# A change to a kernel

A Trainium2 kernel in raw Bass. Each change is traced through the code before it is run; then its result is given, and at the end why.

## The inputs

From the reference program:

~~~python
kernel_name = 'mk_adaln_ffn_d2_seqx_r4_9d24b6'
~~~

The reference program's inputs, by name, type and shape:

~~~text
x: float32 [128, 64, 1024]
itok_B_0_15: int32 [128]
itok_B_6_15: int32 [128]
L0_cond_weights: float32 [16, 64, 64]
L0_ffn_Wq: float32 [64, 1024]
L0_ffn_Wr: float32 [48, 64]
L0_ffn_aux_keys: float32 [256, 64]
L0_ffn_aux_values: float32 [256, 1024]
L0_ffn_Wvd: float32 [64, 1024]
L0_ffn_Wvu: float32 [1024, 64]
L0_ffn_Wu1: float32 [256, 1024]
L0_ffn_bu1: float32 [256]
L0_ffn_Wu2: float32 [1, 256]
L0_ffn_bu2: float32 [1]
L0_ffn_gate_w1: float32 []
L0_ffn_gate_bias: float32 []
L0_ffn_log_rel: float32 [256]
L1_cond_base_weight: float32 [1024, 1024]
L1_cond_base_bias: float32 [1024]
L1_cond_lora_A_w: float32 [32, 16, 1024]
L1_cond_lora_B_w: float32 [32, 1024, 16]
L1_ffn_W_base: float32 [1024, 1024]
L1_ffn_b_base: float32 [1024]
L1_ffn_enc0: float32 [32, 1024]
L1_ffn_enc1: float32 [8, 1024]
L1_ffn_coefs0: float32 [3, 1024, 32]
L1_ffn_coefs1: float32 [3, 1024, 8]
L1_ffn_mask0: bool [3, 1024, 32]
L1_ffn_mask1: bool [3, 1024, 8]
~~~

## The kernel

This version passes the check below. Parts that the changes do not touch are left out, as marked.

~~~python
from contextlib import ExitStack
import numpy as np
import concourse.bass as bass
from concourse import mybir
F32 = mybir.dt.float32
F32R = mybir.dt.float32r
I32 = mybir.dt.int32
U8 = mybir.dt.uint8
ALU = mybir.AluOpType
ACT = mybir.ActivationFunctionType
AX = mybir.AxisListType
P = 128
BATCH, CH, HID = 128, 64, 1024
NT = BATCH * CH // P
KC = HID // P
HALF = HID // 2
NCOND = 16
NLORA, RANK = 32, 16
NUNC = HID // 4
BOT = 64
RDIM = 48
NSLOT = 256
RENC = 40
# ... lines 24 to 28 left out
LBLK = NLORA * RANK // P
# ... lines 30 to 33 left out
VSLOTS = 5
PER = 5
TANH_C = 0.7978845608028654
def f(ap):
    return ap.bitcast(F32)
def product3(pe, out, a_hi, a_lo, b_hi, b_lo, start, stop, skip=False):
    pe.matmul(out, a_hi, b_hi, start=start, stop=False, skip_group_check=skip)
    pe.matmul(out, a_hi, b_lo, start=False, stop=False, skip_group_check=skip)
    return pe.matmul(out, a_lo, b_hi, start=False, stop=stop, skip_group_check=skip)
# ... lines 43 to 48 left out
def build(nc, t):
    with ExitStack() as top:
        def sem(name):
            return top.enter_context(nc.semaphore(name))
        def tile(stack, name, shape, dt=F32, side="left"):
            return stack.enter_context(nc.sbuf_tensor(name, shape, dt, side=side))
        t["w_kinds"] = nc.dram_tensor("w_kinds", (NCOND, CH, 4, CH), F32, kind="Internal").ap()
        t["wa_split"] = nc.dram_tensor("wa_split", (NLORA, P, 2, RANK), F32, kind="Internal").ap()
        t["bk_hi"] = nc.dram_tensor("bk_hi", (NLORA * RANK, HID), F32, kind="Internal").ap()
        t["bk_lo"] = nc.dram_tensor("bk_lo", (NLORA * RANK, HID), F32, kind="Internal").ap()
        pair = [top.enter_context(nc.psum_tensor(f"pair{n}", [P, HID], F32)) for n in range(4)]
# ... lines 60 to 74 left out
        with ExitStack() as folding:
# ... lines 76 to 81 left out
            v["x_loaded"] = [sem(f"v_x_loaded{r}") for r in range(VSLOTS)]
            v["w_loaded"] = [sem(f"v_w_loaded{r}") for r in range(VSLOTS)]
# ... lines 84 to 86 left out
            f_ = {"blk_raw": tile(folding, "blk_raw", [P, KC, P]), "bb": tile(folding, "bb", [P, KC])}
# ... lines 88 to 92 left out
            f_["m_hi"] = tile(top, "m_hi", [P, KC, HID], F32R, side="right")
            f_["m_lo"] = tile(top, "m_lo", [P, KC, HID], F32R, side="right")
# ... lines 95 to 123 left out
def var_load(sp, t, g, v, n, slot):
    x_off = sp.snap(n * (P * HID)) if not isinstance(n, int) else n * P * HID
    used = sp.snap(n - (VSLOTS - 1)) if not isinstance(n, int) else n - (VSLOTS - 1)
    ids = [sp.value_load(g["cond_ids"][:, bass.ds(n * 2 + b, 1)], min_val=0, max_val=NCOND - 1)
           for b in range(2)]
    offs = [sp.snap(i * (CH * 4 * CH)) for i in ids]
    if known_positive(used):
        sp.wait_ge(v["v_lo_ready"], used)
    sp.dma_start(v["v_x"][:, slot, :], bass.AP(t["x"].tensor, x_off, [[HID, P], [1, HID]])
                 ).then_inc(v["x_loaded"][slot], 16)
    if known_positive(used):
        sp.wait_ge(v["v_mm_done"], used)
    for b in range(2):
        src = bass.AP(t["w_kinds"].tensor, offs[b], [[4 * CH, CH], [CH, 2], [1, CH]])
        sp.dma_start(f(v["v_w"][b * CH:(b + 1) * CH, slot, :, b * CH:(b + 1) * CH]), src
                     ).then_inc(v["w_loaded"][slot], 16)
def var_hi(act, v, n, slot, s, turn):
    act.wait_ge(v["x_loaded"][slot], turn * 16)
    if known_positive(n - 1):
        act.wait_ge(v["v_mm_done"], n - 1)
    act.copy(v["v_hi"][:, s, :], v["v_x"][:, slot, :]).then_inc(v["v_hi_ready"], 1)
def var_lo(pool, v, n, slot, s):
    ready = n + 1 if isinstance(n, int) else pool.snap(n + 1)
    pool.wait_ge(v["v_hi_ready"], ready)
    pool.tensor_tensor(v["v_lo"][:, s, :], v["v_x"][:, slot, :], f(v["v_hi"][:, s, :]),
                       ALU.subtract).then_inc(v["v_lo_ready"], 1)
def var_mm(pe, v, n, slot, s, turn):
    pe.wait_ge(v["v_lo_ready"], n + 1)
    pe.wait_ge(v["w_loaded"][slot], turn * 32)
    if known_positive(n - 1):
        pe.wait_ge(v["v_bn_done"], n - 1)
    w_hi, w_lo = v["v_w"][:, slot, 0, :], v["v_w"][:, slot, 1, :]
    out = v["psum"][s]
    for h in range(2):
        c = slice(h * HALF, (h + 1) * HALF)
        last = product3(pe, out[:, c], w_hi, w_lo, v["v_hi"][:, s, c], v["v_lo"][:, s, c], True, True)
    last.then_inc(v["v_mm_done"], 1)
def var_stats(dve, spacer, g, v, n, s):
    dve.wait_ge(v["v_mm_done"], n + 1)
    if known_positive(n - 1):
        dve.wait_ge(v["v_aggr_done"], n - 1)
    dve.bn_stats(g["v_stats"][:, s, 0:6], v["psum"][s][:, 0:HALF])
    dve.bn_stats(g["v_stats"][:, s, 6:12], v["psum"][s][:, HALF:HID]).then_inc(v["v_bn_done"], 1)
    if known_positive(n - 1):
        dve.wait_ge(v["v_var_ready"], n - 1)
    wait_apart(dve, spacer, v["v_bn_done"], n + 1)
    dve.bn_aggr(g["v_mv"][:, s, :], g["v_stats"][:, s, :]).then_inc(v["v_aggr_done"], 1)
    dve.wait_ge(v["v_aggr_done"], n + 1)
    dve.tensor_copy(g["var"][:, bass.ds(n, 1)], g["v_mv"][:, s, 1:2]).then_inc(v["v_var_ready"], 1)
LEFT, RIGHT = slice(0, HALF), slice(HALF, HID)
def setup_stage(nc, t, g, v, f_, pair, sem, tile, folding):
    with ExitStack() as passing:
        fourier = tile(passing, "fourier", [P, KC, HID])
        kf = tile(passing, "kf", [P, KC, HID])
    k_hi = f_["k_hi"] = tile(folding, "k_hi", [P, KC, HID], F32R)
    k_lo = f_["k_lo"] = tile(folding, "k_lo", [P, KC, HID], F32R)
# ... lines 180 to 182 left out
    f_["blk_hi"] = tile(folding, "blk_hi", [P, 2, KC, P], F32R)
# ... lines 184 to 186 left out
    f_["blk_lo"] = tile(folding, "blk_lo", [P, 2, KC, P], F32R)
    with ExitStack() as early:
        enc = tile(early, "enc", [RENC, HID], F32, "right")
        enc_lo = tile(early, "enc_lo", [RENC, HID], F32R, "right")
        enc_hi = tile(early, "enc_hi", [RENC, HID], F32R, "right")
        cs_hi = tile(early, "cs_hi", [RENC, HID], F32R, "right")
        cs_lo = tile(early, "cs_lo", [RENC, HID], F32R, "right")
        w_kinds = tile(early, "w_kinds_sb", [CH, NCOND, 4, CH], F32R, "right")
    names = ("w_in enc_in coefs_in w_plus_ready w_hi_ready w_kinds_ready enc_hi_ready enc_cs_split "
             "wsum_ready cs_mm_done cs_hi_ready s_chain wvu_in wvu_hi_ready").split()
# ... lines 197 to 204 stand in the diff
                         ).then_inc(done[k], 16)
# ... lines 206 to 211 stand in the diff
        load_two(fourier, "fourier", 1, fourier_in)
        load_rows(0)
        load_two(fourier, "fourier", 2, fourier_in)
        load_rows(1)
        load_two(fourier, "fourier", 3, fourier_in)
# ... lines 217 to 243 stand in the diff
        act.dma_start(g["cond_ids"][:], t["cond_ids"]).then_inc(g["ids_in"], 16)
        act.dma_start(enc[:], t["enc"]).then_inc(s["enc_in"], 16)
        act.wait_ge(s["w_in"], 16)
        act.copy(w_kinds[:, :, 0, :], w_raw[:]).then_inc(s["w_hi_ready"], 1)
        act.wait_ge(s["w_plus_ready"], 1)
# ... lines 249 to 273 stand in the diff
            pool.tensor_tensor(k_lo[:, k, RIGHT], kf[:, k, RIGHT], f(k_hi[:, k, RIGHT]), ALU.subtract
                               ).then_inc(f_["k_right"], 1)
# ... lines 276 to 287 stand in the diff
            pe.wait_ge(fourier_in[k // 2], 16)
            for c in (LEFT, RIGHT):
                last = pe.matmul(cs_ps[0:RENC, c], coefs[:, 0, k * RENC:(k + 1) * RENC],
                                 fourier[:, k, c], start=(k == 0), stop=(k == KC - 1))
# ... lines 292 to 316 stand in the diff
        def link(ins):
            chain[0] += 1
            ins.then_inc(s["s_chain"], 1)
            dve.wait_ge(s["s_chain"], chain[0])
# ... lines 321 to 330 left out
        dve.tensor_tensor(w_plus[:], w_raw[:], id_b, ALU.add).then_inc(s["w_plus_ready"], 1)
        dve.wait_ge(s["w_hi_ready"], 2)
        dve.tensor_tensor(w_kinds[:, :, 3, :], w_plus[:], f(w_kinds[:, :, 2, :]), ALU.subtract
                          ).then_inc(s["w_kinds_ready"], 1)
        dve.wait_ge(s["enc_hi_ready"], 1)
# ... lines 336 to 368 stand in the diff
def fold_stage(nc, t, g, v, f_, pair, sem, tile):
    blk_raw, blk_hi, blk_lo = f_["blk_raw"], f_["blk_hi"], f_["blk_lo"]
    k_hi, k_lo, m_hi, m_lo = f_["k_hi"], f_["k_lo"], f_["m_hi"], f_["m_lo"]
    bk_hi, bk_lo = m_hi[:, KC - 1, :], m_lo[:, KC - 1, :]
    s = f_
    zpair = pair[2:4]
    NB = LBLK + KC
# ... lines 376 to 379 left out
    def sync(sp):
        def load_block(b):
            split, off = sp.snap(b), sp.snap(b * (P * HID))
            sp.wait_ge(s["blo_ready"], split)
# ... lines 384 to 393 stand in the diff
                if q == 2:
                    load_block(b + 2)
        for q in range(PER):
            row_load(NB - 1, q)
    def scalar(act):
        def block_hi(b, i):
            act.wait_ge(s["raw_loaded"], b * 16 + 16)
            act.copy(blk_hi[:, i], blk_raw[:]).then_inc(s["bhi_ready"], 1)
        def row_hi(b, q, i):
            var_hi(act, v, tile_of(b, q), q, (i + q) % 2, turn_of(b, q))
        def one(b, i, evac, last=False, old_rows=False):
            row_hi(b, 1, i)
            if old_rows:
                store(b - 1)
            row_hi(b, 2, i)
            if not last:
                block_hi(b + 1, 1 - i)
            row_hi(b, 3, i)
            row_hi(b, 4, i)
            if not last:
                row_hi(b + 1, 0, 1 - i)
            act.wait_ge(s["blk_done"], b + 1)
            evac(zpair[i])
        def evac_m(b):
            def go(z):
                act.copy(m_hi[:, bass.ds(b - LBLK, 1), :].rearrange("p a n -> p (a n)"), z[:]
                         ).then_inc(s["evac_hi_ready"], 1)
# ... lines 421 to 437 stand in the diff
            one(b, 0, evac_m(b))
            one(b + 1, 1, evac_m(b + 1))
        one(NB - 2, 0, evac_m(NB - 2))
        act.wait_ge(s["bk_stored"], 32 * LBLK)
        one(NB - 1, 1, evac_m(NB - 1), last=True)
    def gpsimd(pool):
        def row_lo(b, q, i):
            var_lo(pool, v, tile_of(b, q), q, (i + q) % 2)
        def split(b, i):
            ready = b + 1 if isinstance(b, int) else pool.snap(b + 1)
            pool.wait_ge(s["bhi_ready"], ready)
            pool.tensor_tensor(blk_lo[:, i], blk_raw[:], f(blk_hi[:, i]), ALU.subtract
                               ).then_inc(s["blo_ready"], 1)
        def one(b, i, last=False):
            row_lo(b, 1, i)
            row_lo(b, 2, i)
            if not last:
                split(b + 1, 1 - i)
            row_lo(b, 3, i)
# ... lines 457 to 464 stand in the diff
        one(NB - 2, 0)
        one(NB - 1, 1, last=True)
    def tensor(pe):
        units = [(k, h) for k in range(KC) for h in range(2)]
        cuts = (0, 3, 6, 9, 12, 16)
        def one(b, i, identity=False):
            pe.wait_ge(s["blo_ready"], b + 1)
            pe.wait_ge(s["banks_free"], b + 1)
            z = zpair[i]
# ... lines 474 to 482 stand in the diff
                if q == PER - 1:
                    if identity:
                        d = z[:, bass.ds((b - LBLK) * P, P)]
                        last = pe.matmul(d, g["ident_r"][:], g["ident_r"][:], start=False, stop=True,
# ... lines 487 to 493 stand in the diff
            one(b, 0, identity=True)
            one(b + 1, 1, identity=True)
    def vector(dve):
        spacer = g["spacer"][:]
# ... lines 498 to 526 stand in the diff
    b = {}
    with ExitStack() as passing:
        la_raw = tile(passing, "la_raw", [P, 2, 2, NLORA * RANK])
    for name, shape, dt in (
# ... lines 531 to 552 left out
    def wu_raw():
        return b["out_sb"][:].rearrange("p a (g c) -> p (a g) c", c=KC * GRP)
    def wq_raw(half):
        return b[("probs", "logits")[half]][:].rearrange("p (g c) -> p g c", c=KC * GRP)
    def lora_groups(p, part):
        return b["narrow"][:, A_GROUP[p]:A_GROUP[p] + 2, part].rearrange("p g k r -> p g (k r)")
    def wu_groups(part):
        return b["narrow"][:, 2:2 + NUG, part].rearrange("p g k r -> p g (k r)")
    def wq_groups(half, part):
        first = 2 + NUG + half * (NQG // 2)
        return b["narrow"][:, first:first + NQG // 2, part].rearrange("p g k r -> p g (k r)")
# ... lines 564 to 571 left out
    pm_ps = pair[1]
    pa_ps = pair[2][:, 0:HALF]
    mix_ps = pair[2][:, HALF:HID]
    score_ps = pair[3][:, 0:HALF]
    misc_ps = pair[3][:, HALF:HID]
    av_t = b["out_sb"][:].rearrange("p a (k n) -> p (a k) n", n=NSLOT)
    keys, wr, wtw = b["dot"], b["th"][0:RDIM, 0:2 * BOT], b["penalty"][0:BOT, 0:2 * BOT]
# ... lines 579 to 581 left out
    wa_split = b["pm_lo"][:].rearrange("p (l s r) -> p l s r", s=2, r=RANK)
# ... lines 583 to 587 left out
    moved = [sem(f"out_slot_moved{p}") for p in range(2)]
# ... lines 589 to 603 left out
    def sync(sp):
        def load_x(i, p):
            off = sp.snap(i * (P * HID)) if not isinstance(i, int) else i * P * HID
            split = sp.snap(i - 1) if not isinstance(i, int) else i - 1
            lora = [sp.value_load(g["lora_ids"][:, bass.ds(i * 2 + n, 1)], min_val=0,
                                  max_val=NLORA - 1) for n in range(2)]
# ... lines 610 to 621 left out
        def load_conditions(i, p):
            used = sp.snap(i - 1) if not isinstance(i, int) else i - 1
            cond = [sp.value_load(g["cond_ids"][:, bass.ds(i * 2 + n, 1)], min_val=0,
                                  max_val=NCOND - 1) for n in range(2)]
# ... lines 626 to 631 left out
                             bass.AP(t["w_kinds"].tensor, w_off[n], [[4 * CH, CH], [CH, 4], [1, CH]])
                             ).then_inc(loaded["bd"][p], 16)
        def load_adapters(i, p):
            lora = [sp.value_load(g["lora_ids"][:, bass.ds(i * 2 + n, 1)], min_val=0,
                                  max_val=NLORA - 1) for n in range(2)]
# ... lines 637 to 639 left out
            for n in range(2):
                sp.dma_start(f(b["wa"][:, p, :, n, :]),
                             bass.AP(t["wa_split"].tensor, wa_off[n], [[2 * RANK, P], [RANK, 2], [1, RANK]])
                             ).then_inc(done, 16)
                bk_h = bass.AP(t["bk_hi"].tensor, bk_off[n], [[HID, RANK], [1, HID]])
                bk_l = bass.AP(t["bk_lo"].tensor, bk_off[n], [[HID, RANK], [1, HID]])
                for base, dst, src in ((BOT, "rhs_b", bk_h), (BOT + 2 * RANK, "rhs_b", bk_h),
                                       (0, "rhs_c", bk_l)):
                    r0 = base + n * RANK
                    sp.dma_start(f(b[dst][r0:r0 + RANK, p, :]), src).then_inc(done, 16)
# ... lines 650 to 652 left out
        def store(j, p):
            off = sp.snap(j * (P * HID)) if not isinstance(j, int) else j * P * HID
            ready = sp.snap(j + 1) if not isinstance(j, int) else j + 1
            sp.wait_ge(s["out_ready"], ready)
# ... lines 657 to 662 stand in the diff
        load_x(0, 0)
        for p in range(2):
            sp.dma_start(b["out_sb"][:, p, :], t["wu1_t"][:, p, :]).then_inc(moved[p], 16)
        sp.dma_start(wr, t["wr"]).then_inc(s["router_in"], 16)
        sp.dma_start(keys[:], t["keys_t"]).then_inc(s["router_in"], 16)
        sp.dma_start(logrel, t["log_rel"]).then_inc(s["router_in"], 16)
        sp.dma_start(b["probs"][:], t["wq_t"][:, 0:NSLOT]).then_inc(s["wq_in"], 16)
        sp.dma_start(b["logits"][:], t["wq_t"][:, NSLOT:]).then_inc(s["wq_in"], 16)
# ... lines 671 to 675 left out
        sp.wait_ge(s["cleared"], 1)
# ... lines 677 to 684 left out
        for row, src in ((BOT, logrel_hi), (BOT + 1, logrel_lo)):
# ... lines 686 to 690 left out
        sp.wait_ge(s["wa_ready"], 1)
# ... lines 692 to 695 left out
        sp.wait_ge(s["const_cleared"], 1)
        sp.wait_ge(f_["bk_stored"], 32 * LBLK)
# ... lines 698 to 714 left out
        for p in range(2):
            sp.wait_ge(moved[p], 16 * (NT // 2 + 1))
# ... lines 717 to 730 left out
    def scalar(act):
        def split_x(i, p):
# ... lines 733 to 736 left out
            act.copy(b["xt_hi"][:, p, :], b["xt"][:, p, :]).then_inc(s["xhi_ready"], 1)
        def a_high(i):
            act.wait_ge(a_in[i % 2], 16 * (i // 2 + 1))
            if i > 1:
# ... lines 741 to 765 stand in the diff
        act.wait_ge(s["logrel_placed"], 64)
        def step(n, p):
            if has_old(n):
                act.wait_ge(s["s1b_done"], n)
                act.copy(b["pm_hi"][:, 0:HALF], pm_ps[:, 0:HALF]).then_inc(s["pm_hi0_ready"], 1)
                act.copy(b["pm_hi"][:, HALF:], pm_ps[:, HALF:]).then_inc(s["pm_hi1_ready"], 1)
                act.wait_ge(s["ut_done"], n)
                act.copy(b["lhs_a"][:], misc_ps[:, 0:P])
                act.copy(b["lhs_b"][0:BOT, :], misc_ps[0:BOT, 0:P]).then_inc(s["ut_ready"], 1)
            if has_new(n):
                act.wait_ge(s["s1a_done"], n + 1)
                act.copy(b["pa_hi"][:, p, :], pa_ps[:, 0:PAW]).then_inc(s["pa_hi_ready"], 1)
            if not isinstance(n, int) or n + 1 < NT:
                split_x(n + 1, 1 - p)
            if has_old(n):
                act.wait_ge(s["out_done"], n)
                act.wait_ge(moved[1 - p], arrived(n - 1, 1 - p, 16))
                act.copy(b["out_sb"][:, 1 - p, :], out_ps[:]).then_inc(s["out_ready"], 1)
            if has_new(n):
                act.wait_ge(s["qt_done"], n + 1)
                act.copy(b["q_a"][:], misc_ps[:, 0:P])
                act.copy(b["q_b"][0:BOT, :], misc_ps[0:BOT, 0:P]).then_inc(s["qt_ready"], 1)
# ... lines 788 to 802 left out
                act.activation(c1(UNC), c1(LTANH), ACT.Identity, scale=1.25,
                               bias=g["norm_var"][:, bass.ds(n, 1)]).then_inc(s["unc_ready"], 1)
# ... lines 805 to 807 left out
                act.wait_ge(s["et_done"], n + 1)
                act.copy(b["e_t"][:].rearrange("p c n -> p (c n)"), misc_ps[:, P:3 * P]
                         ).then_inc(s["et_ready"], 1)
# ... lines 811 to 817 stand in the diff
            pool.tensor_tensor(lora_groups(p, 1), b["a_raw"][:, p], f(lora_groups(p, 0)), ALU.subtract)
            pool.tensor_tensor(b["xt_lo"][:, p, :], b["xt"][:, p, :], f(b["xt_hi"][:, p, :]),
                               ALU.subtract).then_inc(s["xlo_ready"], 1)
# ... lines 821 to 825 left out
    def tensor(pe):
        def v_chunks(ks):
            for k in ks:
                pe.wait_ge(f_["banks_free"], LBLK + k + 3)
                if k == 0:
                    pe.wait_ge(v["v_bn_done"], NT - 1)
                    pe.wait_ge(g["wvu_split"], 1)
                for h in range(2):
                    c = slice(h * HALF, (h + 1) * HALF)
                    last = product3(pe, out_ps[:, c], g["wvu_hi"][:, k, :], g["wvu_lo"][:, k, :],
                                    m_hi[:, k, c], m_lo[:, k, c], k == 0, k == KC - 1)
            if ks[-1] == KC - 1:
                last.then_inc(s["v_mm_ready"], 1)
        def wa_chunks(i):
            pe.wait_ge(s["a_split"], i + 1)
            if i == 0:
                pe.wait_ge(f_["banks_free"], LBLK + KC + 2)
            for j in range(2):
                k = 2 * i + j
# ... lines 845 to 873 stand in the diff
            for c in range(2):
                for k in range(KC):
                    last = pe.matmul(out_ps[:, c * BOT:(c + 1) * BOT], av_t[:, k, c * P:(c + 1) * P],
# ... lines 877 to 879 left out
        pe.wait_ge(s["cleared"], 1)
        def step(n, p):
# ... lines 882 to 886 left out
            for k in range(KC):
# ... lines 888 to 903 left out
                if k == 4:
                    pe.wait_ge(s["u_split"], n)
                    pe.transpose(misc_ps[:, 0:P], f(b["u_sb"][:]), g["ident"][:]).then_inc(s["ut_done"], 1)
# ... lines 907 to 931 left out
            if has_new(n):
# ... lines 933 to 941 left out
                if not has_old(n):
                    pe.wait_ge(s["const_placed"], 1)
# ... lines 944 to 981 left out
    def vector(dve):
        spacer = g["spacer"][:]
        chain = [0]
        def link(ins):
            chain[0] += 1
            ins.then_inc(s["m_chain"], 1)
            dve.wait_ge(s["m_chain"], chain[0])
        def a_low(i):
            dve.wait_ge(s["a_hi_ready"], i + 1)
# ... lines 991 to 996 stand in the diff
        dve.wait_ge(s["lvu_ready"], 1)
        link(dve.tensor_scalar(b["lv_d"][:], b["lv_u"][:], -1.0, None, ALU.add))
        link(dve.tensor_scalar(b["lv_is1"][:], b["lv_d"][:], 0.0, None, ALU.is_equal))
# ... lines 1000 to 1002 left out
        link(dve.tensor_tensor(b["lv_num"][:], b["lv_ln"][:], b["lv_is1"][:], ALU.add))
        link(dve.tensor_tensor(b["lv_num"][:], b["lv_num"][:], b["lv_d"][:], ALU.mult))
        link(dve.tensor_tensor(b["lv_log"][:], b["lv_num"][:], var, ALU.mult))
# ... lines 1006 to 1025 stand in the diff
        dve.wait_ge(s["router_mm_done"], 2)
        dve.tensor_scalar(router[0][:], score_ps[:, 2 * BOT:2 * BOT + NSLOT], float(RDIM) ** -0.5, None, ALU.mult)
        link(dve.tensor_scalar(router[1][:], keys[:], float(BOT) ** -0.5, None, ALU.mult))
        halves = [slice(h * NSLOT, (h + 1) * NSLOT) for h in range(2)]
        dve.tensor_copy(b["router_a"][:, halves[0]], router[0][:])
        link(dve.tensor_copy(b["router_a"][:, halves[1]], router[1][:]))
        for h in range(2):
# ... lines 1033 to 1048 stand in the diff
        dve.wait_ge(s["va_ready"], 1)
        for p in range(2):
            last = dve.tensor_tensor(b["rhs_b"][0:BOT, p, :], out_ps[0:BOT, :],
                                     f(b["rhs_a"][0:BOT, :]), ALU.subtract)
        last.then_inc(s["vb_ready"], 1)
        dve.wait_ge(s["mean_done"], 1)
        link(dve.tensor_scalar(b["mean"][:, 1:2], mix_ps[:, 0:1], 1.0 / (NT * P), 1e-6, ALU.mult, ALU.add))
        link(dve.reciprocal(b["mean"][:, 2:3], b["mean"][:, 1:2]))
# ... lines 1057 to 1062 stand in the diff
                dve.tensor_tensor(b["pm_lo"][:, 0:HALF], pm_ps[:, 0:HALF], f(b["pm_hi"][:, 0:HALF]),
                                  ALU.subtract)
                u_ps = misc_ps[:, 3 * P:3 * P + BOT]
                dve.wait_ge(s["u_done"], n)
# ... lines 1067 to 1070 left out
                dve.scalar_tensor_tensor(b["u_sb"][:, BOT:], u_ps, c1(SCALE), f(b["u_sb"][:, 0:BOT]),
                                         ALU.mult, ALU.subtract).then_inc(s["u_split"], 1)
                dve.wait_ge(s["pm_hi1_ready"], n)
                dve.tensor_tensor(b["pm_lo"][:, HALF:], pm_ps[:, HALF:], f(b["pm_hi"][:, HALF:]),
                                  ALU.subtract).then_inc(s["pm_lo1_ready"], 1)
# ... lines 1076 to 1079 left out
                dve.tensor_copy(b["lhs_c"][0:2 * RANK, :], b["hm"][:]).then_inc(s["hhi_ready"], 1)
                dve.tensor_copy(b["lhs_b"][BOT:BOT + 2 * RANK, :], b["hm"][:])
                dve.wait_ge(s["hhi_ready"], n)
                dve.tensor_tensor(b["lhs_b"][BOT + 2 * RANK:, :], b["hm"][:], f(b["lhs_c"][0:2 * RANK, :]),
                                  ALU.subtract).then_inc(s["h_ready"], 1)
            if has_new(n):
                dve.wait_ge(s["pa_hi_ready"], n + 1)
                dve.tensor_tensor(b["pa_lo"][:, p, :], pa_ps[:, 0:PAW], f(b["pa_hi"][:, p, :]),
                                  ALU.subtract).then_inc(s["pa_lo_ready"], 1)
                q_ps = mix_ps[:, NUNC:NUNC + BOT]
                dve.wait_ge(s["mixq_done"], n + 1)
                dve.tensor_copy(b["query"][:, 0:BOT], q_ps).then_inc(s["q_hi_ready"], 1)
# ... lines 1092 to 1099 left out
                wait_apart(dve, spacer, s["score_done"], n + 1)
                dve.max(b["top8"][:], score_ps[:, 0:NSLOT]).then_inc(s["top8_ready"], 1)
                wait_apart(dve, spacer, s["top8_ready"], n + 1)
# ... lines 1103 to 1107 left out
                wait_apart(dve, spacer, s["penalty_ready"], n + 1)
# ... lines 1109 to 1133 left out
                dve.tensor_scalar(c1(GATE), c1(GTANH), 0.5, 0.5, ALU.mult, ALU.add).then_inc(s["gate_ready"], 1)
# ... lines 1135 to 1139 left out
                dve.tensor_tensor(c1(SCALE), c1(GATED), c1(RSUM), ALU.mult).then_inc(s["scale_ready"], 1)
# ... lines 1141 to 1146 left out
    return {"sp": sync, "act": scalar, "pool": gpsimd, "pe": tensor, "dve": vector}
# ... lines 1148 to 1218 left out
~~~

## The check

Each version is built for the chip and then run in the instruction-level simulator with its race detector on. The run must end, and the outputs must be finite and agree with the reference within bounds. A version can fail by a data race, a semaphore race, a deadlock, NaN or inf, wrong values, a read of memory that it has not written, or a refusal by the build. The simulator fills memory that was never written with NaN and refuses most reads of bytes that still belong to an earlier tile. The race detector takes semaphore waits and drains, with what follows from them, as order. Queue order serves between TensorE's matmuls and transposes, except in the row-tile case below; on another engine it does not order a compute instruction's write after an earlier compute instruction's read, whatever the distance. It also counts as data races, when nothing orders them, two engines on one PSUM bank and 32-partition quadrant, reads included; two matmuls from different row tiles of one tiling mode into one bank and quadrant; and two Pool instructions in which different Q7 cores both read or both write the same 16 partitions, the cores being counted from each operand's start partition. A wait on an engine's compute instruction covers its earlier compute instructions. Most reads of SBUF or PSUM bytes last written under another tensor's name are refused, padding included.

## Change 1, to the kernel above

~~~diff
--- before.py
+++ after.py
@@ -197,8 +197,11 @@
     s = {n: sem(n) for n in names}
     fourier_in = [sem(f"fourier_in{k}") for k in range(KC // 2)]
     wbase_in = [sem(f"wbase_in{k}") for k in range(KC // 2)]
-    cs_ps = pair[2]
-    k_ps = (pair[3], pair[2])
+    cs_ps, k_ps, z0 = pair[2], pair[3], pair[2]
+    def slot_of(n):
+        return (n + 1) % VSLOTS
+    def turn(n):
+        return n // VSLOTS + 1
     def sync(sp):
         def load_two(dst, src, k, done):
             sp.dma_start(dst[:, 2 * k:2 * k + 2, :], t[src][2 * k:2 * k + 2].rearrange("k p n -> p k n")
@@ -206,6 +209,13 @@
         def load_rows(n):
             sp.dma_start(v["v_x"][:, n + 1, :], bass.AP(t["x"].tensor, n * P * HID, [[HID, P], [1, HID]])
                          ).then_inc(v["x_loaded"][n + 1], 16)
+        def load_picked_w(n):
+            ids = [sp.value_load(g["cond_ids"][:, 2 * n + b:2 * n + b + 1], min_val=0,
+                                 max_val=NCOND - 1) for b in range(2)]
+            for b in range(2):
+                src = f(w_kinds[:, bass.ds(ids[b], 1), 0:2, :]).rearrange("c n k d -> c (n k) d")
+                sp.dma_start(f(v["v_w"][b * CH:(b + 1) * CH, slot_of(n), :, b * CH:(b + 1) * CH]), src
+                             ).then_inc(v["w_loaded"][slot_of(n)], 16)
         sp.dma_start(coefs[:], t["coefs"]).then_inc(s["coefs_in"], 16)
         sp.dma_start(masks[:], t["masks"]).then_inc(s["coefs_in"], 16)
         load_two(fourier, "fourier", 0, fourier_in)
@@ -217,27 +227,36 @@
         sp.wait_ge(g["zeroed"], 1)
         sp.wait_ge(g["ids_in"], 16)
         sp.wait_ge(s["w_kinds_ready"], 1)
-        for n in range(2):
-            ids = [sp.value_load(g["cond_ids"][:, 2 * n + b:2 * n + b + 1], min_val=0,
-                                 max_val=NCOND - 1) for b in range(2)]
-            for b in range(2):
-                src = f(w_kinds[:, bass.ds(ids[b], 1), 0:2, :]).rearrange("c n k d -> c (n k) d")
-                sp.dma_start(f(v["v_w"][b * CH:(b + 1) * CH, n + 1, :, b * CH:(b + 1) * CH]), src
-                             ).then_inc(v["w_loaded"][n + 1], 16)
+        load_picked_w(0)
+        load_picked_w(1)
         load_two(kf, "w_base_t", 0, wbase_in)
+        load_rows(2)
+        sp.dma_start(f_["blk_raw"][:], left_block(t, 0)).then_inc(f_["raw_loaded"], 16)
+        load_picked_w(2)
+        load_two(kf, "w_base_t", 1, wbase_in)
         sp.wait_ge(s["w_kinds_ready"], 2)
         sp.dma_start(t["w_kinds"].rearrange("n c k d -> c n k d"), f(w_kinds[:])
                      ).then_inc(g["w_stored"], 16)
-        load_two(kf, "w_base_t", 1, wbase_in)
+        load_rows(3)
+        load_picked_w(3)
+        load_two(kf, "w_base_t", 2, wbase_in)
+        sp.dma_start(v["v_x"][:, 0, :], bass.AP(t["x"].tensor, 4 * P * HID, [[HID, P], [1, HID]])
+                     ).then_inc(v["x_loaded"][0], 16)
+        load_picked_w(4)
+        load_two(kf, "w_base_t", 3, wbase_in)
+        sp.wait_ge(f_["blo_ready"], 1)
+        sp.dma_start(f_["blk_raw"][:], left_block(t, P * HID)).then_inc(f_["raw_loaded"], 16)
         sp.wait_ge(g["w_stored"], 16)
-        var_load(sp, t, g, v, 2, 3)
-        load_two(kf, "w_base_t", 2, wbase_in)
-        sp.dma_start(f_["blk_raw"][:], left_block(t, 0)).then_inc(f_["raw_loaded"], 16)
-        load_two(kf, "w_base_t", 3, wbase_in)
-        var_load(sp, t, g, v, 3, 4)
+        for n in range(5, 9):
+            var_load(sp, t, g, v, n, slot_of(n))
     def scalar(act):
+        def rows_high(n):
+            var_hi(act, v, n, slot_of(n), n % 2, turn(n))
+        def block_high(b):
+            act.wait_ge(f_["raw_loaded"], 16 * b + 16)
+            act.copy(f_["blk_hi"][:, b], f_["blk_raw"][:]).then_inc(f_["bhi_ready"], 1)
         def k_high(k):
-            act.wait_ge(f_["k_sum_ready"], k + 1)
+            act.wait_ge(f_["k_sum_ready"], 2 * k + 2)
             act.copy(k_hi[:, k, :], kf[:, k, :]).then_inc(f_["k_hi_ready"], 1)
         act.dma_start(w_raw[:], t["cond_w"]).then_inc(s["w_in"], 16)
         act.dma_start(g["ident"][:], t["ident"]).then_inc(g["ident_in"], 16)
@@ -249,25 +268,30 @@
         act.copy(w_kinds[:, :, 2, :], w_plus[:]).then_inc(s["w_hi_ready"], 1)
         act.wait_ge(s["enc_in"], 16)
         act.copy(enc_hi[:], enc[:]).then_inc(s["enc_hi_ready"], 1)
-        var_hi(act, v, 0, 1, 0, 1)
-        var_hi(act, v, 1, 2, 1, 1)
+        rows_high(0)
+        rows_high(1)
         act.wait_ge(g["zeroed"], 1)
         act.dma_start(g["const_part"][0:1, :], t["b_base"]).then_inc(g["base_in"], 16)
         act.dma_start(f_["bb"][:], t["cond_bias"]).then_inc(g["base_in"], 16)
         act.dma_start(g["lora_ids"][:], t["lora_ids"]).then_inc(g["base_in"], 16)
         act.dma_start(g["lora_mask"][:], t["lora_mask"]).then_inc(g["base_in"], 16)
         act.dma_start(g["wvu_raw"][:], t["wvu"]).then_inc(s["wvu_in"], 16)
-        var_hi(act, v, 2, 3, 0, 1)
         act.wait_ge(s["cs_mm_done"], 1)
         act.mul(cs_hi[:], cs_ps[0:RENC, :], 0.5).then_inc(s["cs_hi_ready"], 1)
-        for k in range(KC):
+        rows_high(2)
+        k_high(0)
+        block_high(0)
+        rows_high(3)
+        for k in range(1, KC):
             k_high(k)
-            if k == 5:
-                act.wait_ge(f_["raw_loaded"], 16)
-                act.copy(f_["blk_hi"][:, 0], f_["blk_raw"][:]).then_inc(f_["bhi_ready"], 1)
-                var_hi(act, v, 3, 4, 1, 1)
+            if k >= 3:
+                rows_high(k + 1)
+        block_high(1)
         act.wait_ge(s["wvu_in"], 16)
         act.copy(g["wvu_hi"][:], g["wvu_raw"][:]).then_inc(s["wvu_hi_ready"], 1)
+        rows_high(9)
+        act.wait_ge(f_["blk_done"], 1)
+        act.copy(f_["m_hi"][:, KC - 1, :], z0[:]).then_inc(f_["evac_hi_ready"], 1)
     def gpsimd(pool):
         def k_low(k):
             pool.wait_ge(f_["k_hi_ready"], k + 1)
@@ -276,12 +300,20 @@
         pool.memset(f(v["v_w"][:]), 0.0)
         pool.memset(g["const_part"][:], 0.0).then_inc(g["zeroed"], 1)
         pool.memset(g["ones"][:], 1.0)
+        def rows_low(n):
+            var_lo(pool, v, n, slot_of(n), n % 2)
         for n in range(3):
-            var_lo(pool, v, n, n + 1, n % 2)
-        for k in range(KC):
+            rows_low(n)
+        k_low(0)
+        rows_low(3)
+        for k in range(1, KC):
             k_low(k)
-            if k == 5:
-                var_lo(pool, v, 3, 4, 1)
+            if k >= 3:
+                rows_low(k + 1)
+        pool.wait_ge(f_["bhi_ready"], 2)
+        pool.tensor_tensor(f_["blk_lo"][:, 1], f_["blk_raw"][:], f(f_["blk_hi"][:, 1]), ALU.subtract
+                           ).then_inc(f_["blo_ready"], 1)
+        rows_low(9)
     def tensor(pe):
         def cs_part(k):
             pe.wait_ge(s["wsum_ready"], 1)
@@ -292,25 +324,46 @@
             if k == KC - 1:
                 last.then_inc(s["cs_mm_done"], 1)
         def k_chunk(k):
+            e = slice(k * P, (k + 1) * P)
+            for h, c in enumerate((LEFT, RIGHT)):
+                if k == 0:
+                    pe.wait_ge(s["enc_cs_split"], 2)
+                else:
+                    pe.wait_ge(f_["k_sum_ready"], 2 * k - 1 + h)
+                product3(pe, k_ps[:, c], enc_hi[:, e], enc_lo[:, e], cs_hi[:, c], cs_lo[:, c], True, True
+                         ).then_inc(f_["k_mm_done"], 1)
+        def first_block(k):
             if k == 0:
-                pe.wait_ge(s["enc_cs_split"], 2)
-            if k > 1:
-                pe.wait_ge(f_["k_sum_ready"], k - 1)
-            e = slice(k * P, (k + 1) * P)
+                pe.wait_ge(f_["blo_ready"], 1)
+            pe.wait_ge(f_["k_left"], k + 1)
+            pe.wait_ge(f_["k_right"], k + 1)
             for c in (LEFT, RIGHT):
-                last = product3(pe, k_ps[k % 2][:, c], enc_hi[:, e], enc_lo[:, e], cs_hi[:, c], cs_lo[:, c],
-                                True, True)
-            last.then_inc(f_["k_mm_done"], 1)
+                last = product3(pe, z0[:, c], f_["blk_hi"][:, 0, k, :], f_["blk_lo"][:, 0, k, :],
+                                k_hi[:, k, c], k_lo[:, k, c], k == 0, k == KC - 1)
+            if k == KC - 1:
+                last.then_inc(f_["blk_done"], 1)
+        def rows_mm(n):
+            var_mm(pe, v, n, slot_of(n), n % 2, turn(n))
         for k in range(KC):
             cs_part(k)
             if k == 5:
-                var_mm(pe, v, 0, 1, 0, 1)
-        var_mm(pe, v, 1, 2, 1, 1)
-        for k in range(KC):
+                rows_mm(0)
+        rows_mm(1)
+        k_chunk(0)
+        k_chunk(1)
+        rows_mm(2)
+        k_chunk(2)
+        first_block(0)
+        rows_mm(3)
+        k_chunk(3)
+        first_block(1)
+        for k in range(4, KC):
             k_chunk(k)
-            if k == 1:
-                var_mm(pe, v, 2, 3, 0, 1)
-        var_mm(pe, v, 3, 4, 1, 1)
+            first_block(k - 2)
+            rows_mm(k)
+        first_block(KC - 2)
+        first_block(KC - 1)
+        rows_mm(8)
     def vector(dve):
         spacer = g["spacer"][:]
         chain = [0]
@@ -336,33 +389,47 @@
         dve.tensor_tensor(enc_lo[:], enc[:], f(enc_hi[:]), ALU.subtract).then_inc(s["enc_cs_split"], 1)
         def k_sum(k):
             dve.wait_ge(wbase_in[k // 2], 16)
-            dve.wait_ge(f_["k_mm_done"], k + 1)
-            dve.tensor_tensor(kf[:, k, :], kf[:, k, :], k_ps[k % 2][:, :], ALU.add).then_inc(f_["k_sum_ready"], 1)
+            for h, c in enumerate((LEFT, RIGHT)):
+                dve.wait_ge(f_["k_mm_done"], 2 * k + h + 1)
+                dve.tensor_tensor(kf[:, k, c], kf[:, k, c], k_ps[:, c], ALU.add).then_inc(f_["k_sum_ready"], 1)
         def k_low(k):
             dve.wait_ge(f_["k_hi_ready"], k + 1)
             dve.tensor_tensor(k_lo[:, k, LEFT], kf[:, k, LEFT], f(k_hi[:, k, LEFT]), ALU.subtract
                               ).then_inc(f_["k_left"], 1)
-        var_stats(dve, spacer, g, v, 0, 0)
+        def rows_stats(n):
+            var_stats(dve, spacer, g, v, n, n % 2)
+        rows_stats(0)
         dve.wait_ge(s["cs_hi_ready"], 1)
         dve.scalar_tensor_tensor(cs_lo[:], cs_ps[0:RENC, :], 0.5, f(cs_hi[:]), ALU.mult,
                                  ALU.subtract).then_inc(s["enc_cs_split"], 1)
-        var_stats(dve, spacer, g, v, 1, 1)
-        for k in range(KC):
+        rows_stats(1)
+        k_sum(0)
+        k_sum(1)
+        k_low(0)
+        dve.wait_ge(f_["bhi_ready"], 1)
+        dve.tensor_tensor(f_["blk_lo"][:, 0], f_["blk_raw"][:], f(f_["blk_hi"][:, 0]), ALU.subtract
+                          ).then_inc(f_["blo_ready"], 1)
+        rows_stats(2)
+        k_sum(2)
+        k_low(1)
+        rows_stats(3)
+        k_sum(3)
+        k_low(2)
+        for k in range(4, KC):
             k_sum(k)
-            if k:
-                k_low(k - 1)
-            if k == 2:
-                var_stats(dve, spacer, g, v, 2, 0)
-            if k == 6:
-                dve.wait_ge(f_["bhi_ready"], 1)
-                dve.tensor_tensor(f_["blk_lo"][:, 0], f_["blk_raw"][:], f(f_["blk_hi"][:, 0]), ALU.subtract
-                                  ).then_inc(f_["blo_ready"], 1)
+            k_low(k - 1)
+            if k < KC - 1:
+                rows_stats(k)
         dve.tensor_copy(g["ident_r"][:], g["ident"][:]).then_inc(f_["banks_free"], 2)
         k_low(KC - 1)
-        var_stats(dve, spacer, g, v, 3, 1)
+        rows_stats(7)
         dve.wait_ge(s["wvu_hi_ready"], 1)
         dve.tensor_tensor(g["wvu_lo"][:], g["wvu_raw"][:], f(g["wvu_hi"][:]), ALU.subtract
                           ).then_inc(g["wvu_split"], 1)
+        rows_stats(8)
+        dve.wait_ge(f_["evac_hi_ready"], 1)
+        dve.tensor_tensor(f_["m_lo"][:, KC - 1, :], z0[:], f(f_["m_hi"][:, KC - 1, :]), ALU.subtract
+                          ).then_inc(f_["banks_free"], 1)
     return {"sp": sync, "act": scalar, "pool": gpsimd, "pe": tensor, "dve": vector}
 def left_block(t, off):
     return bass.AP(t["left_blocks"].tensor, off, [[HID, P], [P, KC], [1, P]])
@@ -384,10 +451,6 @@
             sp.dma_start(blk_raw[:], left_block(t, off)).then_inc(s["raw_loaded"], 16)
         def row_load(b, q):
             var_load(sp, t, g, v, tile_of(b, q), q)
-        for q in range(PER):
-            row_load(0, q)
-        sp.wait_ge(s["blo_ready"], 1)
-        sp.dma_start(blk_raw[:], left_block(t, P * HID)).then_inc(s["raw_loaded"], 16)
         with sp.Fori(0, NB - 2) as b:
             for q in range(PER):
                 row_load(b + 1, q)
@@ -421,17 +484,15 @@
             return go
         def evac_bk(b):
             def go(z):
-                if b:
-                    act.wait_ge(s["bk_stored"], b * 32)
+                act.wait_ge(s["bk_stored"], b * 32)
                 act.copy(bk_hi, z[:]).then_inc(s["evac_hi_ready"], 1)
             return go
         def store(b):
             act.wait_ge(s["banks_free"], b + 3)
             for part, src in (("bk_hi", bk_hi), ("bk_lo", bk_lo)):
                 act.dma_start(t[part][b * P:(b + 1) * P, :], f(src)).then_inc(s["bk_stored"], 16)
-        row_hi(0, 0, 0)
-        for b in range(LBLK):
-            one(b, b % 2, evac_bk(b), old_rows=b > 0)
+        for b in range(1, LBLK):
+            one(b, b % 2, evac_bk(b), old_rows=True)
         store(LBLK - 1)
         with act.Fori(0, KC // 2 - 1) as j:
             b = j * 2 + LBLK
@@ -457,8 +518,8 @@
             row_lo(b, 4, i)
             if not last:
                 row_lo(b + 1, 0, 1 - i)
-        row_lo(0, 0, 0)
-        with pool.Fori(0, NB // 2 - 1) as j:
+        one(1, 1)
+        with pool.Fori(1, NB // 2 - 1) as j:
             b = j * 2
             one(b, 0)
             one(b + 1, 1)
@@ -474,9 +535,6 @@
             for q in range(PER):
                 for k, h in units[cuts[q]:cuts[q + 1]]:
                     c = slice(h * HALF, (h + 1) * HALF)
-                    if isinstance(b, int) and b == 0 and h == 0:
-                        pe.wait_ge(s["k_left"], k + 1)
-                        pe.wait_ge(s["k_right"], k + 1)
                     last = product3(pe, z[:, c], blk_hi[:, i, k, :], blk_lo[:, i, k, :],
                                     k_hi[:, k, c], k_lo[:, k, c], k == 0,
                                     k == KC - 1 and not identity, skip=identity)
@@ -487,7 +545,7 @@
                                          skip_group_check=True)
                     last.then_inc(s["blk_done"], 1)
                 var_mm(pe, v, tile_of(b, q), q, (i + q) % 2, turn_of(b, q))
-        for b in range(LBLK):
+        for b in range(1, LBLK):
             one(b, b % 2)
         with pe.Fori(0, KC // 2) as j:
             b = j * 2 + LBLK
@@ -498,29 +556,30 @@
         def one(b, i, lo, hi, beside=None):
             for q in range(PER):
                 var_stats(dve, spacer, g, v, tile_of(b, q), (i + q) % 2)
-                if beside is not None and q < PER - 1:
+                if beside is not None:
                     beside(b, q)
             dve.wait_ge(s["evac_hi_ready"], b + 1)
             dve.tensor_tensor(lo, zpair[i][:], f(hi), ALU.subtract).then_inc(s["banks_free"], 1)
         def const_step(b, q):
-            n = b * (PER - 1) + q
-            k, src = n // 2, (k_hi, k_lo)[n % 2]
-            if n:
-                dve.wait_ge(s["c_chain"], n)
-            else:
-                dve.wait_ge(g["base_in"], 64)
-                dve.wait_ge(s["k_right"], KC)
-            dve.scalar_tensor_tensor(part[:], f(src[:, k, :]), s["bb"][:, k:k + 1], part[:], ALU.mult,
+            if q % 2 == 0:
+                return
+            k, lo = b - LBLK, q // 2
+            src = (k_hi, k_lo)[lo][:, bass.ds(k, 1), :].rearrange("p a n -> p (a n)")
+            dve.wait_ge(s["c_chain"], k * 2 + (lo + 1))
+            dve.scalar_tensor_tensor(part[:], f(src), s["bb"][:, bass.ds(k, 1)], part[:], ALU.mult,
                                      ALU.add).then_inc(s["c_chain"], 1)
         def m_rows(b):
             return [m[:, bass.ds(b - LBLK, 1), :].rearrange("p a n -> p (a n)") for m in (m_lo, m_hi)]
         part = g["const_part"]
-        for b in range(LBLK):
-            one(b, b % 2, bk_lo, bk_hi, const_step)
+        for b in range(1, LBLK):
+            one(b, b % 2, bk_lo, bk_hi)
+        dve.wait_ge(g["base_in"], 64)
+        dve.wait_ge(s["k_right"], KC)
+        dve.memset(spacer, 0.0).then_inc(s["c_chain"], 1)
         with dve.Fori(0, KC // 2) as j:
             b = j * 2 + LBLK
-            one(b, 0, *m_rows(b))
-            one(b + 1, 1, *m_rows(b + 1))
+            one(b, 0, *m_rows(b), const_step)
+            one(b + 1, 1, *m_rows(b + 1), const_step)
     return {"sp": sync, "act": scalar, "pool": gpsimd, "pe": tensor, "dve": vector}
 def main_stage(nc, t, g, v, f_, pair, sem, tile, st):
     m_hi, m_lo = f_["m_hi"], f_["m_lo"]
@@ -657,6 +716,7 @@
             sp.dma_start(bass.AP(t["out"].tensor, off, [[HID, P], [1, HID]]), b["out_sb"][:, p, :]
                          ).then_inc(moved[p], 16)
         sp.wait_ge(v["v_mm_done"], NT)
+        sp.wait_ge(f_["c_chain"], 2 * KC + 1)
         sp.wait_ge(g["base_in"], 64)
         load_lora_a(0)
         load_lora_a(1)
@@ -741,25 +801,26 @@
                 act.wait_ge(s["wa_mm_done"], i - 1)
             act.copy(a_part(i, 0), la_raw[:, i % 2]).then_inc(s["a_hi_ready"], 1)
         act.wait_ge(v["v_mm_done"], NT)
+        act.wait_ge(f_["c_chain"], 2 * KC + 1)
+        a_high(0)
+        a_high(1)
         act.wait_ge(s["lvu_ready"], 1)
         act.activation(b["lv_ln"][:], b["lv_u"][:], ACT.Ln).then_inc(s["ln_ready"], 1)
-        a_high(0)
-        a_high(1)
         split_x(0, 0)
-        for p in range(2):
-            act.wait_ge(moved[p], 16)
-        act.copy(wu_groups(0), wu_raw()).then_inc(s["wu_hi_ready"], 1)
-        act.wait_ge(s["wq_in"], 32)
-        act.copy(wq_groups(0, 0), wq_raw(0))
-        act.copy(wq_groups(1, 0), wq_raw(1)).then_inc(s["wu_hi_ready"], 1)
-        a_high(2)
-        a_high(3)
         act.wait_ge(s["const_done"], 1)
         act.wait_ge(s["const_cleared"], 1)
         for row in (2 * RANK, BOT):
             for p in range(2):
                 last = act.copy(b["rhs_c"][row:row + 1, p, :], pm_ps[row:row + 1, :])
         last.then_inc(s["const_hi_ready"], 1)
+        for p in range(2):
+            act.wait_ge(moved[p], 16)
+        act.copy(wu_groups(0), wu_raw()).then_inc(s["wu_hi_ready"], 1)
+        a_high(2)
+        act.wait_ge(s["wq_in"], 32)
+        act.copy(wq_groups(0, 0), wq_raw(0))
+        act.copy(wq_groups(1, 0), wq_raw(1)).then_inc(s["wu_hi_ready"], 1)
+        a_high(3)
         act.wait_ge(s["v_mm_ready"], 1)
         act.copy(b["rhs_a"][:], out_ps[:]).then_inc(s["va_ready"], 1)
         act.wait_ge(s["gates_ready"], 1)
@@ -811,7 +872,11 @@
         steps(act, step)
     def gpsimd(pool):
         pool.wait_ge(v["v_mm_done"], NT)
+        pool.wait_ge(f_["c_chain"], 2 * KC + 1)
         pool.memset(f(b["bd"][:]), 0.0).then_inc(s["cleared"], 1)
+        pool.wait_ge(s["cleared"], 1)
+        pool.memset(f(b["rhs_c"][2 * RANK:BOT, :, :]), 0.0).then_inc(s["const_cleared"], 1)
+        pool.wait_ge(s["const_cleared"], 1)
         def split_x(i, p):
             ready = i + 1 if isinstance(i, int) else pool.snap(i + 1)
             pool.wait_ge(s["xhi_ready"], ready)
@@ -845,29 +910,29 @@
                 last = product3(pe, misc_ps, g["wvu_hi"][:, k, :], g["wvu_lo"][:, k, :],
                                 a_part(i, 0)[:, j, :], a_part(i, 1)[:, j, :], k == 0, k == KC - 1)
             last.then_inc(s["wa_mm_done"], 1)
-        v_chunks((0, 1, 2))
-        wa_chunks(0)
-        v_chunks((3, 4))
-        wa_chunks(1)
-        v_chunks((5, 6))
-        pe.wait_ge(s["router_in"], 48)
-        pe.matmul(score_ps[0:BOT, 0:2 * BOT], wr[:, 0:BOT], wr, start=True, stop=True
-                  ).then_inc(s["router_mm_done"], 1)
-        wa_chunks(2)
-        v_chunks((7,))
-        pe.wait_ge(s["wtw_ready"], 1)
-        pe.matmul(score_ps[:, 2 * BOT:2 * BOT + NSLOT], wtw, keys[0:BOT, :], start=True, stop=True
-                  ).then_inc(s["router_mm_done"], 1)
-        wa_chunks(3)
+        v_chunks((0, 1))
         pe.wait_ge(v["v_bn_done"], NT)
-        pe.wait_ge(f_["c_chain"], 2 * KC)
+        pe.wait_ge(f_["c_chain"], 2 * KC + 1)
         for h in range(2):
             c = slice(h * HALF, (h + 1) * HALF)
             last = pe.matmul(pm_ps[:, c], g["ones"][:], g["const_part"][:, c], start=True, stop=True)
         last.then_inc(s["const_done"], 1)
+        v_chunks((2, 3, 4))
+        wa_chunks(0)
+        pe.wait_ge(s["router_in"], 48)
+        pe.matmul(score_ps[0:BOT, 0:2 * BOT], wr[:, 0:BOT], wr, start=True, stop=True
+                  ).then_inc(s["router_mm_done"], 1)
+        v_chunks((5,))
+        wa_chunks(1)
+        v_chunks((6, 7))
+        pe.wait_ge(s["wtw_ready"], 1)
+        pe.matmul(score_ps[:, 2 * BOT:2 * BOT + NSLOT], wtw, keys[0:BOT, :], start=True, stop=True
+                  ).then_inc(s["router_mm_done"], 1)
         pe.wait_ge(s["lsum1_ready"], 1)
         pe.matmul(mix_ps[:, 0:1], g["ones"][:], b["mean"][:, 0:1], start=True, stop=True
                   ).then_inc(s["mean_done"], 1)
+        wa_chunks(2)
+        wa_chunks(3)
         def value_operand():
             pe.wait_ge(s["av_in"], 32)
             pe.wait_ge(s["vb_ready"], 1)
@@ -991,6 +1056,8 @@
             dve.tensor_tensor(a_part(i, 1), la_raw[:, i % 2], f(a_part(i, 0)), ALU.subtract
                               ).then_inc(s["a_split"], 1)
         dve.wait_ge(v["v_mm_done"], NT)
+        a_low(0)
+        a_low(1)
         dve.wait_ge(v["v_var_ready"], NT)
         var = g["var"][:]
         dve.tensor_scalar(b["lv_u"][:], var, 1.0, None, ALU.add).then_inc(s["lvu_ready"], 1)
@@ -1006,20 +1073,22 @@
         dve.tensor_reduce(b["mean"][:, 0:1], b["lv_log"][:], AX.X, ALU.add).then_inc(s["lsum1_ready"], 1)
         dve.memset(f(b["q_b"][BOT:P, :]), 1.0)
         dve.memset(f(b["lhs_c"][:]), 1.0)
-        dve.memset(f(b["rhs_c"][2 * RANK:BOT, :, :]), 0.0).then_inc(s["const_cleared"], 1)
-        a_low(0)
-        a_low(1)
+        dve.wait_ge(s["router_mm_done"], 1)
+        dve.tensor_copy(wtw, score_ps[0:BOT, 0:2 * BOT]).then_inc(s["wtw_ready"], 1)
         dve.wait_ge(s["wu_hi_ready"], 1)
         dve.tensor_tensor(wu_groups(1), wu_raw(), f(wu_groups(0)), ALU.subtract
                           ).then_inc(s["wu_split"], 1)
-        dve.wait_ge(s["router_mm_done"], 1)
-        dve.tensor_copy(wtw, score_ps[0:BOT, 0:2 * BOT]).then_inc(s["wtw_ready"], 1)
         a_low(2)
         dve.wait_ge(s["wu_hi_ready"], 2)
         for half in range(2):
             last = dve.tensor_tensor(wq_groups(half, 1), wq_raw(half), f(wq_groups(half, 0)), ALU.subtract)
         last.then_inc(s["wu_split"], 1)
         a_low(3)
+        dve.wait_ge(s["const_hi_ready"], 1)
+        for p in range(2):
+            last = dve.tensor_tensor(b["rhs_c"][BOT:BOT + 1, p, :], pm_ps[BOT:BOT + 1, :],
+                                     f(b["rhs_c"][BOT:BOT + 1, p, :]), ALU.subtract)
+        last.then_inc(s["const_placed"], 1)
         dve.wait_ge(s["router_in"], 48)
         link(dve.tensor_copy(logrel_hi, logrel))
         dve.tensor_tensor(logrel_lo, logrel, f(logrel_hi), ALU.subtract).then_inc(s["router_split"], 1)
@@ -1033,16 +1102,6 @@
             last = dve.tensor_tensor(b["router_b"][0:BOT, halves[h]], router[h][0:BOT, :],
                                      f(b["router_a"][0:BOT, halves[h]]), ALU.subtract)
         last.then_inc(s["router_split"], 1)
-        dve.wait_ge(s["wa_mm_done"], KC // 2)
-        wa3 = misc_ps.rearrange("p (l r) -> p l r", r=RANK)
-        link(dve.tensor_copy(wa_split[:, :, 0, :], wa3))
-        dve.tensor_tensor(wa_split[:, :, 1, :], wa3, f(wa_split[:, :, 0, :]), ALU.subtract
-                          ).then_inc(s["wa_ready"], 1)
-        dve.wait_ge(s["const_hi_ready"], 1)
-        for p in range(2):
-            last = dve.tensor_tensor(b["rhs_c"][BOT:BOT + 1, p, :], pm_ps[BOT:BOT + 1, :],
-                                     f(b["rhs_c"][BOT:BOT + 1, p, :]), ALU.subtract)
-        last.then_inc(s["const_placed"], 1)
         dve.wait_ge(s["row_in"], 48)
         dve.tensor_scalar(b["gates"][:, 3:6], b["gates"][:, 0:3], 0.5, None, ALU.mult
                           ).then_inc(s["gates_ready"], 1)
@@ -1057,6 +1116,11 @@
         link(dve.tensor_scalar(b["lv_num"][:], b["lv_log"][:], b["mean"][:, 2:3], 0.5, ALU.mult, ALU.mult))
         dve.tensor_scalar(g["norm_var"][:], b["lv_num"][:], 1.25, None, ALU.add
                           ).then_inc(s["norm_ready"], 1)
+        dve.wait_ge(s["wa_mm_done"], KC // 2)
+        wa3 = misc_ps.rearrange("p (l r) -> p l r", r=RANK)
+        link(dve.tensor_copy(wa_split[:, :, 0, :], wa3))
+        dve.tensor_tensor(wa_split[:, :, 1, :], wa3, f(wa_split[:, :, 0, :]), ALU.subtract
+                          ).then_inc(s["wa_ready"], 1)
         def step(n, p):
             if has_old(n):
                 dve.wait_ge(s["pm_hi0_ready"], n)
~~~

### Trace

1. The hunks in order.
   - Setup banks: `k_ps` becomes `pair[3]` only; `z0` is `pair[2]`, shared with `cs_ps`. `slot_of` and `turn` are added.
   - Setup sync: `load_picked_w` and row loads for tiles 2..4, `blk_raw` for blocks 0 and 1, `var_load` for 5..8.
   - Setup scalar, gpsimd, tensor, vector: tiles up to 8, `rows_high(9)`, block 0 multiplied and evacuated, `k_sum_ready` and `k_mm_done` counted by halves.
   - Fold: block 0 is dropped on every engine; `const_step` moves to blocks 4..11, with `c_chain` ending at 2*KC+1.
   - Main: waits on `c_chain`, `rhs_c` memset on Pool, constants earlier, `wa_ready` later.

2. Tile numbering. LBLK = 32*16/128 = 4 and NB = 12. Setup once held tiles 0..3 and fold 60, so block b, slot q is tile 4+5b+q. Tile 9 is (1,0), slot 0. `slot_of(9)` = 0 and `turn(9)` = 2, so x waits 32. `slot_of(4)` = 0 with turn 1, `slot_of(5)` = 1 with turn 2, `slot_of(8)` = 4 with turn 2. Parity: 9%2 = 1, and fold uses (1+0)%2 = 1. The counts join.

3. Can `rows_high(9)` starve? Its load is `row_load(1,0)`, first trip of fold's `sp.Fori`. SP gets there after `var_load(8)`, which needs `v_lo_ready` and `v_mm_done` at 4; tile 9 needs 5. ACT then needs `v_mm_done` 8, given by `rows_mm(7)`, which does not depend on tile 9. The printed dictionaries and cross-stage waits are consistent with one stream per engine; no barrier is printed.

4. k halves. `k_chunk(k)` half h waits for `2*k-1+h`; `k_sum(k-1)` half h raises the count to 2(k-1)+h+1, the same value. For k=1 these are 1 and 2, for k=4 they are 7 and 8, for k=7 13 and 14. Each half of `pair[3]` is one 2 KiB bank, so DVE reading LEFT while TensorE writes RIGHT uses different banks. `k_high(k)` waits 2k+2, both halves.

5. Setup deadlock, first trips. PE issues chunks 0 and 1, then tile 2. Tile 2 needs `v_lo_ready` 3, from Pool's `rows_low(2)`, behind ACT's `rows_high(2)` with mm 1. `first_block(0)` needs blk_lo 0 from DVE, behind `k_low(0)` and `bhi_ready` 1. ACT supplies these after `k_sum_ready` 2. `raw_loaded` 16 comes from SP without a wait on them.
   Middle, k=5: `k_chunk(5)` needs `k_sum(4)`; `first_block(3)` needs `k_left` 4, issued in DVE trip 4; `rows_mm(5)` needs `rows_high(5)`, ACT trip 4, with mm 4.
   Last: `rows_mm(7)` needs `rows_high(7)` with mm 6. `first_block(7)` needs the eighth k halves, which DVE issues before `rows_stats(7)`. `rows_mm(8)` needs mm 7 and bn 7. No cycle results.

6. Does z0 collide with the cs readers? PE waits `blo_ready` 1 before `first_block(0)`. DVE raises it after reading `cs_ps` for `cs_lo`, having waited for ACT's `cs_hi_ready`. Both readers are covered. The z0 groups use `start` only at k=0; other groups fall in other banks, so the accumulation bits described by the Trainium skill's PSUM page survive.

7. Block handoff. SP reloads `blk_raw` after `blo_ready` 1, so both readers are finished. Pool's increment to 2 follows through `raw_loaded` 32 and `bhi_ready` 2, so the increments from two engines are ordered. Fold block 1 waits `banks_free` 2 before using `pair[3]`; the increment by 2 follows the last `k_sum`. Block 2 needs 3, after DVE's read of z0. The final total is 2+1+11 = 14, which `wa_chunks(0)` requires.

8. The new writes into `m_hi` and `m_lo` chunk 7 may fall on released right-side tiles. Is `w_kinds` still being read? Its last picked DMA is tile 4, whose `w_loaded` is waited by `rows_mm(4)`. The DRAM store is waited by SP before `var_load(5)`, whose data `rows_mm(5)` waits for. `blk_done` 1 follows on PE, then ACT and DVE. The `enc` and `cs` operands finish before it too. `fourier` is read before `cs_mm_done`, which ACT waits for before `k_high(0)`.

9. Fold evacuation. ACT's block 1 waits `bk_stored` 32; `store(0)` in `one(1, ..., old_rows=True)` waits `banks_free` 3, given by setup DVE. Writing blk_hi slot 0 for block 2 follows `row_hi(1,2)`, tile 11, needing mm 10, after all block 0 matmuls. Pool runs block 1, pairs 2..9 by `Fori(1, 5)`, then 10 and 11.

10. `const_step`. The spacer memset sets `c_chain` to 1. At b=4, q=1 waits 1 and q=3 waits 2; at b=5 the waits are 3 and 4; at b=11 they are 15 and 16, leaving 17 = 2*KC+1. Each in-place update of `part` waits for its predecessor. `base_in` 64 and `k_right` KC come first.

11. Later life of k. SP, ACT and Pool wait 17 before main-stage writes. DVE's own write after its reads is a question, because queue order is insufficient here. DVE first does `a_low(0)`, behind `a_hi_ready`, which ACT raises after 17; `lv_u` now follows that. This closes the hazard by semaphore.

12. Main PE. `pm_ps` is `pair[1]`: `v_bn_done` NT and `c_chain` 17 are waited. Router and `misc_ps` matmuls follow `wa_chunks(0)` with `banks_free` 14. `wtw_ready` needs only router 1 and sits before DVE's `wu_hi_ready` wait. `a_high(3)` needs wa mm 2, ahead of `v_chunks((6, 7))`. The mean matmul needs `lsum1_ready`, issued early on DVE. ACT's constants need Pool's `const_cleared`, with no circle.

13. Pool memset of `rhs_c` covers partitions 32..63, SBUF only, legal for GpSimd. It waits for the `bd` memset's semaphore. ACT waits `const_cleared` before writing row 32.

14. `wa_ready` now sits behind `row_in`, `va_ready` and `mean_done`. The last two come from ACT and PE without `wa_ready` in printed lines. The `row_in` DMAs stand in omitted lines; if SP issued them after its `wa_ready` wait there would be a circle, but no printed line shows that. `misc_ps` reuse at step 0 passes through DVE's query work, which follows the `wa3` reads.

15. Forecast: no fault follows from the printed lines. The riskiest new access is DVE's write of `m_lo` chunk 7 over possibly shared bytes, closed by `f_["evac_hi_ready"], 1` behind `blk_done`. The residual risk is the hidden `row_in` placement and tile aliases. A pass is expected.

Verdict before the run: it passes the check (chance of passing: 76 in 100).

### Result

The version passed the check. It also gave the right result on a Trainium2 chip.

## Why change 1 passed

A near version failed with a data race:

~~~text
RaceCondition: Single-core race (core 0)
WRITE(t_dot) without proper synchronization with prior op READ(k_lo) which is DVE instruction #354, but this WRITE is only synchronized with DVE instructions through #345. The current op is SDMA packets on HWDGE queue of SP (qSPDynamicHW) engines 0,1,2,3,4,5,6,7,8,9,10,11,12,13,14,15 (#223 on engine 0).
[cut]
~~~

From that version to this one:

~~~diff
--- before.py
+++ after.py
@@ -717,4 +717,5 @@
                          ).then_inc(moved[p], 16)
         sp.wait_ge(v["v_mm_done"], NT)
+        sp.wait_ge(f_["c_chain"], 2 * KC + 1)
         sp.wait_ge(g["base_in"], 64)
         load_lora_a(0)
@@ -801,4 +802,5 @@
             act.copy(a_part(i, 0), la_raw[:, i % 2]).then_inc(s["a_hi_ready"], 1)
         act.wait_ge(v["v_mm_done"], NT)
+        act.wait_ge(f_["c_chain"], 2 * KC + 1)
         a_high(0)
         a_high(1)
@@ -871,7 +873,9 @@
     def gpsimd(pool):
         pool.wait_ge(v["v_mm_done"], NT)
+        pool.wait_ge(f_["c_chain"], 2 * KC + 1)
         pool.memset(f(b["bd"][:]), 0.0).then_inc(s["cleared"], 1)
         pool.wait_ge(s["cleared"], 1)
         pool.memset(f(b["rhs_c"][2 * RANK:BOT, :, :]), 0.0).then_inc(s["const_cleared"], 1)
+        pool.wait_ge(s["const_cleared"], 1)
         def split_x(i, p):
             ready = i + 1 if isinstance(i, int) else pool.snap(i + 1)
~~~

TensorE's block products already read k_hi and k_lo through block 11. Moving `const_step` from blocks 0..3 to blocks 4..11 makes DVE read them until near the end of the fold as well. DVE's last read of them, b=11, q=3, takes k_lo chunk 7. DVE issues it after the statistics of tile 4+55+3 = 62.

The main stage's older guard, `wait_ge(v["v_mm_done"], NT)`, does not cover that read. The product of tile 63 waits only for `v_bn_done` 62, which is the statistics of tile 61. The read of k_hi at q=1 comes before those and is covered; the k_lo read is not.

`sp.wait_ge(f_["c_chain"], 2 * KC + 1)` closes it. The count is 1 from the spacer memset plus 16 steps, so 17 means that DVE's last read has finished.

The near version lacks this line. Its message fits: an SP DMA writes `t_dot` over `READ(k_lo)`, DVE #354, while synchronised only through #345. The same wait on ACT and Pool likely guards their overlays; the message names neither.

The deciding rule, in the message and the check: a wait covers only DVE instructions up to the one it reaches. Pool's added `const_cleared` wait separates a memset starting at partition 32 from later Pool writes; its removal alone is not run.

The trace in hindsight. The forecast was right. Step 11 decided it: it put SP, ACT and Pool behind 17 and DVE behind `a_hi_ready`. It did not show why `v_mm_done` NT falls short.

Step 5 is false in "the eighth k halves, which DVE issues before `rows_stats(7)`": DVE issues only the left half; the right comes from Pool's `k_low(7)` through `k_right`.

Step 15 is false in "The riskiest new access is DVE's write of `m_lo` chunk 7": the near run puts the exposed access at the late k_lo read. Step 13 leaves out Pool's wait after the second memset.

Step 14 rested on left-out lines for `row_in`; steps 8 and 15 guessed at aliases. The pass settles the `row_in` circle and the alias doubts for the simulator, and the chip gave the right result.

To carry over. When a change moves an engine's last read of a reused buffer to a later place, recount which instruction each reusing engine's existing wait really reaches, here `v_mm_done` NT reaching only the statistics of tile 61, and look for a wait on the moved read itself.
